# A change to a kernel

A Trainium2 kernel in raw Bass. Each change is traced through the code before it is run; then its result is given, and at the end why.

## The inputs

From the reference program:

~~~python
kernel_name = 'mk_adj_resnorm_d4_adj_256_762a5c'
~~~

The reference program's inputs, by name, type and shape:

~~~text
x: float32 [2708, 256]
adj: float32 [2708, 2708]
L0_gnn_gat_W: float32 [3, 256, 256]
L0_gnn_gat_a: float32 [3, 512, 1]
L0_gnn_edge_Wih: float32 [768, 256]
L0_gnn_edge_Whh: float32 [768, 256]
L0_gnn_edge_bih: float32 [768]
L0_gnn_edge_bhh: float32 [768]
L0_gnn_node_Wih: float32 [768, 256]
L0_gnn_node_Whh: float32 [768, 256]
L0_gnn_node_bih: float32 [768]
L0_gnn_node_bhh: float32 [768]
L1_gnn_W: float32 [256, 256]
L1_gnn_b: float32 [256]
L2_gnn_W: float32 [2, 256, 128]
L2_gnn_a: float32 [2, 256, 1]
L3_gnn_W: float32 [256, 256]
L3_gnn_a_src: float32 [4, 64]
L3_gnn_a_dst: float32 [4, 64]
L3_gnn_bias: float32 [256]
~~~

## The kernel

This version passes the check below. Parts that the changes do not touch are left out, as marked.

~~~python
from contextlib import ExitStack, contextmanager
import numpy as np
import concourse.bass as bass
from concourse import mybir
F32 = mybir.dt.float32
BF16 = mybir.dt.bfloat16
I32 = mybir.dt.int32
U8 = mybir.dt.uint8
ALU = mybir.AluOpType
ACT = mybir.ActivationFunctionType
AX_X = mybir.AxisListType.X
RMAX = bass.bass_isa.ReduceOp.max
P = 128
# ... lines 14 to 18 left out
T = -(-N // R)
TAIL = N - (T - 1) * R
RPC = 4
W = RPC * R
CW2 = RPC * R2
SIZES = (4, 4, 4, 3, 3, 4)
WIDE = 3
CH = len(SIZES)
FIRST_TILE = [sum(SIZES[:c]) for c in range(CH + 1)]
assert FIRST_TILE[CH] == T
QUADS = T // 4
LOADS = (QUADS + 1) // 2
H0, H2, H3 = 3, 2, 4
# ... lines 32 to 60 left out
        before = self.count
# ... lines 62 to 68 left out
def wid(c):
    return min(N, FIRST_TILE[c + 1] * R) - col(c)
def col(c):
    return FIRST_TILE[c] * R
def chunk_of(t):
    return max(c for c in range(CH) if FIRST_TILE[c] <= t)
def slot_of(t):
    return t - FIRST_TILE[chunk_of(t)]
def rows_in(c):
    return [kp(t) for t in range(FIRST_TILE[c], FIRST_TILE[c + 1])]
def blocks2(c):
    rows = min(CW2, N - c * CW2)
    return [min(R2, rows - r) for r in range(0, rows, R2)]
def rows_done(c):
    return min(N, CW2 * (c + 1))
def whole_after(c):
    return [t for t in range(T) if all((2 * r + 1) % N < rows_done(c) and (2 * r) % N < rows_done(c)
                                       for r in (t * R, min(N, t * R + R) - 1))
            and (2 * (t * R) // N == (2 * (min(N, t * R + R) - 1) + 1) // N or rows_done(c) == N)]
BATCH = [[t for t in whole_after(c) if c == 0 or t not in whole_after(c - 1)] for c in range(CH)]
ORDER = sum(BATCH, [])
assert sorted(ORDER) == list(range(T))
assert all(sum(len(b) for b in BATCH[:c + 1]) <= sum(len(blocks2(i)) for i in range(c + 1)) for c in range(CH))
def batch_end(b):
    return sum(len(i) for i in BATCH[:b + 1])
def wide(c):
    return min(WW, N - c * WW)
def before(m):
    return m // (T - 1) * T + m % (T - 1)
def strips_landed(n):
    return sum(16 * (H0 if j % T == T - 1 else 1) for j in range(n % 4, n + 1, 4))
def tiles_in(c):
    return len(rows_in(c))
class WideLoad:
    def __init__(self, i):
        self.i, self.buf = i, i % WIDE
        self.c, self.k = divmod(i, LOADS * 2)
        self.tiles = range(4 * self.k, min(4 * self.k + 4, T))
# ... lines 107 to 115 stand in the diff
    V, S, G, PE = nc.vector, nc.scalar, nc.gpsimd, nc.tensor
    e_rows = nc.dram_tensor("e_rows", (H0, T * R), F32).ap()
    d_rows = nc.dram_tensor("d_rows", (H0, T * R), F32).ap()
    m_rows = nc.dram_tensor("m_rows", (CH, H0 * W), F32).ap()
    r2_rows = nc.dram_tensor("r2_rows", (H2, T * R), F32).ap()
    r3_rows = nc.dram_tensor("r3_rows", (H3, T * R), F32).ap()
    adj_T = nc.dram_tensor("adj_T", (N, N), F32).ap()
    hw_rows = nc.dram_tensor("hw_rows", (N, H0 * D), F32).ap()
    heads2 = nc.dram_tensor("heads2", (H2 * N, C2), F32).ap()
    with ExitStack() as ctx:
        ARENA = 53208
        arena = ctx.enter_context(nc.sbuf_tensor("arena", [P, ARENA], F32))
        psum = ctx.enter_context(nc.psum_tensor("banks", [P, 8, 512], F32))
        top = [0]
        def sb(*shape, dt=F32):
            n = int(np.prod(shape))
            words = n if dt == F32 else (n + 1) // 2 if dt == BF16 else (n + 3) // 4
            a = arena[:, top[0]:top[0] + words]
            top[0] += words + words % 2
            assert top[0] <= ARENA, top[0]
            if dt != F32:
                a = a.bitcast(dt)[:, 0:n]
            if len(shape) > 1:
                names = "abcd"[:len(shape)]
                a = a.rearrange(f"p ({' '.join(names)}) -> p {' '.join(names)}", **dict(zip(names, shape)))
            return a
        def sem(name):
            return ctx.enter_context(nc.semaphore(name))
        ident = sb(P)
        ones = sb(P)
        zrow = sb(BANK, dt=BF16)
        xnat = sb(T, D)
        dn = sb(T)
        rowsum = sb(T)
# ... lines 150 to 170 left out
        has_neg = sb(1)
        has_neg_int = has_neg.bitcast(I32)
# ... lines 173 to 212 left out
        m_bc = sb(2, H0, W)
# ... lines 214 to 282 left out
        def bank(i, n=1):
            return psum[:, i:i + n, :].rearrange("p b n -> p (b n)")
# ... lines 285 to 298 left out
        steps = dict(A="transposed diag_ok at_ok mask_ok e21_free summed", C="relu_ok clamp_ok y_ok p_ok")
# ... lines 300 to 308 left out
        l2_scaled, l2_p, l2_mm, l2_read, l2_heads = (sem(f"l2_{s}") for s in ("scaled", "p", "mm", "read", "heads"))
# ... lines 310 to 312 left out
        den_log, nst_ok, nst_ps, nst_sb, m_out = (sem(s) for s in ("den_log", "nst_ok", "nst_ps", "nst_sb", "m_out"))
# ... lines 314 to 319 left out
        g_tps, g_tok, g_ready, g_pre, g_thok, g_tok2, g_nok = (
# ... lines 321 to 370 left out
        def head_of(n, h):
            c, t = divmod(n, T)
            if t < T - 1:
                return (E[0:R, n % 3, h, 0:wid(c)], m_bc[0:R, c % 2, h, 0:wid(c)], e_neg[0:R, h, t:t + 1], e6[0:R, h, t:t + 1])
            part = slice(h * GAP, (h + 1) * GAP)
            return E[part, n % 3, 0, 0:wid(c)], m_bc[part, c % 2, h, 0:wid(c)], e_tail[part, 1:2], e_tail[part, 0:1]
# ... lines 377 to 381 left out
        def shifts_there(eng, c):
            if c:
                eng.wait_ge(mbc_in, 16 * c)
            else:
                eng.wait_ge(nst_sb, H0)
        def h1_bank(t):
            return 4 + t % 4 if t < FIRST_TILE[CH - 1] else (1, 3, 5)[(t - FIRST_TILE[CH - 1]) % 3]
# ... lines 389 to 403 left out
        def empty(c, last, acc, width, dst):
            if not last:
                return V.tensor_copy(dst[:, FIRST_TILE[c]:FIRST_TILE[c + 1], :], acc[:, 0:tiles_in(c) * width].rearrange(
                    "p (r d) -> p r d", r=tiles_in(c)))
            nf = tiles_in(c) - 1
            V.tensor_copy(dst[:, FIRST_TILE[c]:T - 1, :], acc[:, 0:nf * width].rearrange("p (r d) -> p r d", r=nf))
            return V.tensor_copy(dst[0:TAIL, T - 1, :], acc[0:TAIL, nf * width:(nf + 1) * width])
        def wide_load(sp, i):
# ... lines 412 to 416 left out
            nf = tiles_in(ld.c) - (ld.c == CH - 1)
# ... lines 418 to 421 left out
        def row_load(sp, i):
            if i > RPC:
                sp.wait_ge(b_rowfree, i - RPC)
            load(sp, arow[0:kp(i), :], adj[i * R:i * R + kp(i), :], b_in)
        def unit_loads(sp, n):
            c, t = divmod(n, T)
            s, w = sw["C"], wid(c)
            if n >= 4:
                sp.wait_ge(s["p_ok"], n - 3)
            src = adj_T[t * R:t * R + kp(t), col(c):col(c) + w]
            if t == T - 1:
                for h in range(H0):
                    load(sp, strips[n % 4][h * GAP:h * GAP + TAIL, 0:w], src, s["blk_in"][n % 4])
                return
            load(sp, strips[n % 4][0:R, 0:w], src, s["blk_in"][n % 4])
            m = n - c
            if m >= 3:
                sp.wait_ge(s["mm_done"], before(m - 3) + 1)
            load(sp, hs[0:R, m % 3, :], hw_rows[t * R:(t + 1) * R, :], hs_in[m % 3])
# ... lines 441 to 448 left out
        def maxima_row(sp, c):
            nt = tiles_in(c)
            sp.wait_ge(nst_sb, H0 + c)
            load(sp, m_rows[c:c + 1, 0:H0 * nt * R].rearrange("a (k p) -> (a k) p", p=R), rows_s[0:H0 * nt, 0:R], m_out)
            sp.wait_ge(m_out, 16 * c)
            if c >= 2:
                sp.wait_ge(sw["C"]["relu_ok"], (H0 - 1) * T * (c - 1))
                sp.wait_ge(sw["C"]["clamp_ok"], T * (c - 1))
            load(sp, m_bc[:, c % 2, :, 0:wid(c)], m_rows[c:c + 1, 0:H0 * nt * R].rearrange(
# ... lines 458 to 469 left out
        def sp_rows(sp, k, dram, heads, bc):
            sp.wait_ge(rows[k][2], 2 if k == "d" else 1)
            load(sp, dram.rearrange("h (t p) -> (h t) p", p=R), (d_s if k == "d" else rows_s)[0:heads * T, 0:R], rows[k][3])
# ... lines 473 to 476 left out
            if k == "r3":
                for h in range(heads):
# ... lines 479 to 481 left out
        def _(sp):
# ... lines 483 to 495 left out
                load(sp, wcat2[:, kk, 0:D].rearrange("p (h f) -> p h f", h=H2), W2[:, f, :].rearrange("h k f -> k h f"),
                     late_in)
                load(sp, wcat3[:, kk, 0:D], W3[f, :], late_in)
                load(sp, w1n[:, kk, :], W1[f, :], late_in)
            load(sp, a2_bc.rearrange("p h s f -> p (h s f)"), flat(a2.rearrange("h f o -> (h f o)")), late_in)
            load(sp, a3_bc[:, 0].rearrange("p h f -> p (h f)"), flat(a_src.rearrange("h f -> (h f)")), late_in)
            load(sp, a3_bc[:, 1].rearrange("p h f -> p (h f)"), flat(a_dst.rearrange("h f -> (h f)")), late_in)
            load(sp, b1_bc, flat(b1), late_in)
            load(sp, b3_bc, flat(b3), late_in)
            diag = bass.AP(adj.tensor, 0, [[N + 1, R], [R * (N + 1), T - 1], [1, 1]])
            sp.dma_start(dn[0:R, 0:T - 1].unsqueeze(2), diag, allow_slow_non_contiguous=True).then_inc(late_in, 16)
            diag_tail = bass.AP(adj.tensor, (T - 1) * R * (N + 1), [[N + 1, TAIL], [1, 1]])
            sp.dma_start(dn[0:TAIL, T - 1:T], diag_tail, allow_slow_non_contiguous=True).then_inc(late_in, 16)
            for i in range(2, CH * LOADS * 2):
                wide_load(sp, i)
            stage_end(sp, "sp")
            def hw_store(t):
                nr = kp(t)
                sp.wait_ge(hw_first, t + 1)
                sp.wait_ge(hw_second, t + 1)
                load(sp, hw_rows[t * R:t * R + nr, :], hw_ring[0:nr, t % HWR, :], hw_out[t % HWR])
            def score_load(h):
                load(sp, e_bc[:, h, :], e_rows[h:h + 1, 0:N].partition_broadcast(P).rearrange("p a n -> p (a n)"),
                     e_rest if h else rows["e"][4])
            sp_rows(sp, "e", e_rows, H0, None)
            score_load(0)
            hw_store(0)
            sp.wait_ge(rows["d"][2], 2)
            load(sp, d_rows.rearrange("h (t p) -> (h t) p", p=R), d_s[0:H0 * T, 0:R], rows["d"][3])
            hw_store(1)
            for h in range(1, H0):
                score_load(h)
                hw_store(h + 1)
            for t in range(H0 + 1, T):
                hw_store(t)
# ... lines 531 to 539 stand in the diff
                c, t = divmod(n, T)
# ... lines 541 to 550 stand in the diff
                    sp.wait_ge(b_exp, H0 * T)
                    for i, (w, b) in enumerate(((e_Wih, e_bih), (e_Whh, e_bhh), (n_Wih, n_bih), (n_Whh, n_bhh))):
                        load(sp, g_wn[:, i], w.rearrange("(g p) k -> p g k", p=P), g_in)
                        load(sp, g_bias[:, i], b.partition_broadcast(P), g_in)
            sp.wait_ge(g_wok, 16)
            for n in range(UNITS):
                strip1(sp, n)
            stage_end(sp, "sp")
            sp_rows(sp, "r2", r2_rows, H2, r2_bc)
            outs = 0
            for c in range(CH):
                sp.wait_ge(l2_heads, H2 * sum(len(blocks2(i)) for i in range(c + 1)))
                full = sum(nr == R2 for nr in blocks2(c))
                for h in range(H2):
                    f, r0 = slice(h * C2, (h + 1) * C2), h * N + c * CW2
                    dst = heads2[r0:r0 + full * R2, :].rearrange("(t p) c -> p t c", p=R2)
                    for p0, p1 in ((0, 112), (112, R2)):
                        load(sp, dst[p0:p1], tmp[p0:p1, c * RPC:c * RPC + full, f], h2_out)
                        outs += 1
                    if full < len(blocks2(c)):
                        r1 = r0 + full * R2
                        for p0, p1 in ((0, 96), (96, blocks2(c)[-1])):
                            load(sp, heads2[r1 + p0:r1 + p1, :], tmp[p0:p1, c * RPC + full, f], h2_out)
                            outs += 1
                sp.wait_ge(h2_out, 16 * outs)
                if c:
                    sp.wait_ge(h2_back, 16 * batch_end(c - 1))
                for t in BATCH[c]:
                    load(sp, tmp2[0:kp(t), t, :], heads2.rearrange("(n g) c -> n (g c)", g=H2)[t * R:t * R + kp(t), :], h2_back)
            sp.wait_ge(l2_read, CH)
            sp.wait_ge(ln2_x, T)
            for n in range(3):
                strip3(sp, n)
            stage_end(sp, "sp")
# ... lines 585 to 612 left out
        def _(pool):
            link = Chain(pool, pool_link)
            G.memset(edge3, STEEP / 2 + 1.0).then_inc(const_ok, 1)
            G.memset(ones, 1.0)
# ... lines 617 to 641 left out
            def maxima(i, heads):
                pool.wait_ge(cm_in, i + 2)
                G.partition_all_reduce(cmax[:, 0:heads], cpart[:, 0:heads], P, RMAX).then_inc(cm_ok, 1)
# ... lines 645 to 673 left out
        def pe_project(pe, i, wcat, cols, between=None):
# ... lines 675 to 694 left out
            def node_sum(q):
# ... lines 696 to 698 left out
                return PE.matmul(bank(4)[:, 0:D], ones[0:kp(t), :], rhs, start=q == 0, stop=q == T - 1)
# ... lines 700 to 713 left out
        def pe_rows(k, src, heads, b=5):
            PE.transpose(bank(b)[0:heads * T, 0:P], src, ident[:, :]).then_inc(rows[k][1], 1)
# ... lines 716 to 718 left out
        def _(pe):
# ... lines 720 to 828 left out
            def maxima_turned(c):
                nt = tiles_in(c)
                pe.wait_ge(nst_ok, H0 + c)
                PE.transpose(bank(6)[0:H0 * nt, 0:P], nst[:, 0:H0 * nt], ident).then_inc(nst_ps, 1)
# ... lines 833 to 842 left out
            for h in range(H0):
                pe.wait_ge(nst_ok, h + 1)
                PE.matmul(bank(5 + h), ones, srow[:, 0, h * W:(h + 1) * W], start=True, stop=True).then_inc(nst_ps, 1)
            pe.wait_ge(hw_first, T)
            pe.wait_ge(hw_second, T)
            for n in range(UNITS):
# ... lines 849 to 854 left out
                elif c == 0:
# ... lines 856 to 861 left out
                                            E[0:R, n % 3, h, 0:wid(c)], start=t == 0 and h == 0, stop=False)
                        else:
                            ins = PE.matmul(bank(2 * (c % 2) + f)[:, 0:wid(c)], hs_tail[0:STACK, f * P:(f + 1) * P],
                                            E[0:STACK, n % 3, 0, 0:wid(c)], start=False, stop=True)
                ins.then_inc(s["mm_done"], 1)
                if t == 17 and c + 1 < CH:
                    maxima_turned(c + 1)
                if c == CH - 1 and 2 <= t < 18:
                    weights_turned(t - 2)
            pe.wait_ge(g_wok, 16)
            def gate_transposes(t):
                if t >= 2:
                    pe.wait_ge(g_tok, t - 1)
                for kk in range(KD):
                    ins = PE.transpose(bank(4 + t % 2)[:, kk * P:kk * P + kp(t)], xnat[0:kp(t), t, kk * P:(kk + 1) * P],
                                       ident[0:kp(t), 0:kp(t)])
                ins.then_inc(g_tps, 1)
            gate_transposes(0)
            pe.wait_ge(s["acc_free"], CH)
            for t in range(T):
                nr = kp(t)
                if t + 1 < T:
                    gate_transposes(t + 1)
                pe.wait_ge(g_tok, t + 1)
                for g in range(2):
                    if t:
                        pe.wait_ge(g_pre, 2 * t + g - 1)
                    wi, wh = g_wT[:, 2 * g], g_wT[:, 2 * g + 1]
                    rz, nh = bank(2 * g)[0:nr], bank(2 * g + 1)[0:nr]
                    for kk in range(KD):
                        X, Hh = (supT, esT)[g][:, kk, t * R:t * R + nr], sT[:, t % 2, kk, 0:nr]
                        PE.matmul(rz, X, wi[:, kk, 0:2 * D], start=kk == 0, stop=False)
                        PE.matmul(rz, Hh, wh[:, kk, 0:2 * D], start=False, stop=kk == 1)
                        PE.matmul(nh[:, 0:D], X, wi[:, kk, 2 * D:3 * D], start=kk == 0, stop=False, skip_group_check=True)
# ... lines 896 to 906 stand in the diff
                if chunk_of(t) == c:
                    pe.wait_ge(l1_mask, n + 1)
                for f in range(KD):
                    ins = PE.matmul(bank(2 * (c % 2) + f)[:, 0:wid(c)], xd[0:kp(t), t, f * P:(f + 1) * P],
                                    strips1[0:kp(t), n % 4, 0:wid(c)], start=t == 0, stop=t == T - 1)
                ins.then_inc(l1_mm, 1)
            def product_h1(t):
                pe.wait_ge(l1_raw, chunk_of(t) + 1)
                if h1_shared(t) is not None:
                    pe.wait_ge(l1_added, h1_shared(t) + 1)
                for kk in range(KD):
                    ins = PE.matmul(bank(h1_bank(t))[0:kp(t), 0:D], rawT1[:, kk, t * R:t * R + kp(t)], w1T[:, kk, :],
                                    start=kk == 0, stop=kk == KD - 1)
                ins.then_inc(l1_h1, 1)
            for n in range(UNITS):
                c, t = divmod(n, T)
                products_1(n)
                if c and 2 <= t < 2 + tiles_in(c - 1):
                    product_h1(FIRST_TILE[c - 1] + t - 2)
            pe.wait_ge(l1_added, FIRST_TILE[CH - 1])
            pe_project(pe, 1, wcat2, D + 2 * H2, lambda: [product_h1(t) for t in range(FIRST_TILE[CH - 1], T)])
            stage_end(pe, "pe")
            pe.wait_ge(fg_ok, 1)
            pe_rows("r2", smalls[:, 6, 0:H2 * T], H2)
            pe.wait_ge(l2_scaled, 1)
            for n in range(UNITS):
                c, t = divmod(n, T)
                b0 = 3 * (c % 2)
                if t == 0:
                    if c >= 2:
                        pe.wait_ge(l2_read, c - 1)
                    begun = set()
                for h in range(H2):
                    pe.wait_ge(l2_p, n * H2 + h + 1)
# ... lines 941 to 994 left out
        def act_project(act, i, between={}):
            xt_ps, xt_ok, proj_ps, proj_ok = projs[i]
            order = ORDER if i == 2 else range(T)
            for q, t in enumerate(order):
# ... lines 999 to 1003 left out
                S.copy(xT[:, q % 2, :, 0:kp(t)], psT[q % 2][:, 0:D].rearrange("p (k n) -> p k n", k=KD)[:, :, 0:kp(t)]
                       ).then_inc(xt_ok, 1)
            if i:
                act.wait_ge(sum_ps, i)
                S.copy(sum_bc, bank(4)[:, 0:D]).then_inc(sum_ok, 1)
        def act_rows(act, k, heads):
            act.wait_ge(rows[k][1], 2 if k == "d" else 1)
            dst, b = (d_s, 4) if k == "d" else (rows_s, 5)
            S.copy(dst[0:heads * T, :], bank(b)[0:heads * T, 0:P]).then_inc(rows[k][2], 1)
        def act_copy_sweep(act):
            s = sw["A"]
            def supports(c):
                act.wait_ge(s["mm_done"], (c + 1) * T)
                S.copy(supT[:, :, col(c):col(c) + wid(c)], bank(2 * (c % 2), 2).rearrange("p (f n) -> p f n", f=KD)[:, :, 0:wid(c)]
                       ).then_inc(s["acc_free"], 1)
            for n in range(UNITS):
# ... lines 1020 to 1024 left out
                S.copy(AT[0:kp(t), n % 4, 0:wid(c)], psT[n % 2][0:kp(t), 0:wid(c)]).then_inc(s["at_ok"], 1)
# ... lines 1026 to 1034 left out
        def _(act):
            for g in range(PAIRS):
                act.wait_ge(projs[0][0], g + 1)
                w = kp(2 * g) + kp(2 * g + 1)
                S.copy(supT[:, :, 2 * g * R:2 * g * R + w], psT[g % 2].rearrange("p (k n) -> p k n", k=KD)[:, :, 0:w]
                       ).then_inc(projs[0][1], 1)
            for c in range(-(-N // W)):
                lo, hi = c * W, min(N, c * W + W)
                act.wait_ge(u_mm, c + 1)
                S.copy(u_rows[:, lo:hi], bank(c % 2)[0:2 * H0, 0:hi - lo]).then_inc(u_sb, 1)
# ... lines 1045 to 1047 left out
            def node_copy(t):
# ... lines 1049 to 1051 left out
                S.copy(xT[:, t % 2, :, 0:kp(t)], psT[t % 2][:, 0:D].rearrange("p (k n) -> p k n", k=KD)[:, :, 0:kp(t)]
                       ).then_inc(xt_ok, 1)
            def second_part(t):
                act.wait_ge(proj_ps, t + 1)
                if t >= HWR:
                    act.wait_ge(hw_out[t % HWR], 16 * (t // HWR))
                S.copy(hw_ring[0:kp(t), t % HWR, BANK:H0 * D], bank(2 * (t % 3) + 1)[0:kp(t), 0:H0 * D - BANK]).then_inc(hw_second, 1)
            def node_step(t):
                if t + 1 < T:
                    node_copy(t + 1)
                second_part(t)
            node_copy(0)
            node_copy(1)
            all_here(act, "act")
            s = sw["C"]
            negative = act.value_load(has_neg_int[0:1, 0:1])
            def weights(i, h, general):
                j = place(i, h)
                if general:
                    for q in range(4):
                        act.wait_ge(gen_free, j * 4 + q + 1)
                        if j < FIRST and q == 0:
                            load(act, arow, adj[i * R:(i + 1) * R, :], gen_in)
                        load(act, d_bc, d_rows[h:h + 1, q * (N // 4):(q + 1) * (N // 4)].partition_broadcast(P).rearrange(
                            "p a n -> p (a n)"), gen_in)
                act.wait_ge(b_negm, j + 1)
                S.activation(srow[0:kp(i), j % 2, :], srow[0:kp(i), j % 2, :], ACT.Exp, bias=negm[0:kp(i), h, i:i + 1],
                             accum_out=den[0:kp(i), h, i:i + 1]).then_inc(b_exp, 1)
            def denominators(c):
                nt = tiles_in(c)
                act.wait_ge(b_exp, H0 * (FIRST_TILE[c] + nt))
                S.activation(lden[:, 0:H0 * nt].rearrange("p (h t) -> p h t", h=H0), den[:, :, FIRST_TILE[c]:FIRST_TILE[c] + nt], ACT.Ln,
                             scale=float(H0)).then_inc(den_log, 1)
            def maxima_out(c):
                nt = tiles_in(c)
                act.wait_ge(nst_ps, H0 + c)
                S.copy(rows_s[0:H0 * nt, :], bank(6)[0:H0 * nt, 0:P]).then_inc(nst_sb, 1)
            def distances(n, general):
# ... lines 1090 to 1096 stand in the diff
                if n < 3:
                    for q in range(max(0, 2 * n - 1), 2 * n + 1):
                        act.wait_ge(hw_out[q], 16 * len(range(q, T, HWR)))
                if t == T - 1 and c == 0:
# ... lines 1101 to 1107 stand in the diff
                act.wait_ge(s["clamp_ok"], n + 1)
                e = E[0:R, n % 3, :, 0:wid(c)] if t < T - 1 else E[0:STACK, n % 3, 0, 0:wid(c)]
                S.activation(e, e, ACT.Exp, scale=-1.0).then_inc(s["y_ok"], 1)
            def weights_copied(n):
                i, kk, g0 = n // 4, n // 2 % 2, 3 * (n % 2)
                act.wait_ge(g_wps, n + 1)
                S.copy(g_wT[:, i, kk, g0 * P:(g0 + 3) * P], bank(4 + n % 2)[:, 0:3 * P]).then_inc(g_wok, 1)
            def sums(c):
                act.wait_ge(s["mm_done"], (c + 1) * T)
                S.copy(esT[:, :, col(c):col(c) + wid(c)], bank(2 * (c % 2), 2).rearrange("p (f n) -> p f n", f=KD)[:, :, 0:wid(c)]
                       ).then_inc(s["acc_free"], 1)
            def all_units(general):
                second_part(0)
                act_rows(act, "e", H0)
                act_rows(act, "d", H0)
                for t in range(1, EARLY):
                    node_step(t)
                if general:
                    act.wait_ge(rows["d"][3], 16)
                for h in range(H0):
                    for i in range(RPC):
                        j = place(i, h)
                        for t in beside(j):
                            if t < T - 1:
                                node_step(t)
                        weights(i, h, general)
# ... lines 1134 to 1154 stand in the diff
                    if c == CH - 1 and 4 <= t < 20:
                        weights_copied(t - 4)
                    if n + 1 < UNITS and general:
                        distances(n + 1, general)
                sums(CH - 1)
            with act.If(negative != 0):
                all_units(True)
            with act.Else():
                all_units(False)
            def roots(b):
                cols = slice(*BATCHES[b])
                act.wait_ge(ln_var, b + 1)
                S.activation(rstd[:, cols], rstd[:, cols], ACT.Sqrt).then_inc(ln_std, 1)
            def scaled_rows(t):
                act.wait_ge(ln0_x, t + 1)
                S.activation(xd[0:kp(t), t, :], xnat[0:kp(t), t, :], ACT.Copy, scale=rowsum[0:kp(t), t:t + 1]).then_inc(ln0_xd, 1)
            def gate_copy(t):
                act.wait_ge(g_tps, t + 1)
                if t >= 2:
                    act.wait_ge(g_ready, 2 * t - 2)
                S.copy(sT[:, t % 2, :, 0:kp(t)], bank(4 + t % 2)[:, 0:D].rearrange("p (i n) -> p i n", n=P)[:, :, 0:kp(t)]
                       ).then_inc(g_tok, 1)
            gate_copy(0)
            act.wait_ge(deg_in, 1)
            S.activation(degs, degs, ACT.Sqrt).then_inc(deg_out, 1)
            for t in range(T):
                nr = kp(t)
                for lo, hi in BATCHES[1:]:
                    if t == lo + 2:
                        roots(BATCHES.index((lo, hi)) - 1)
                for g in range(2):
                    if g and t + 1 < T:
                        gate_copy(t + 1)
                    act.wait_ge(g_pre, 2 * t + g + 1)
                    S.activation(g_th[0:nr], g_rz[0:nr], ACT.Tanh, scale=0.5).then_inc(g_thok, 1)
                    act.wait_ge(g_tok2, 2 * t + g + 1)
                    S.activation(g_n[0:nr], g_t[0:nr], ACT.Tanh).then_inc(g_nok, 1)
                    for k in normed_at(t, g):
                        scaled_rows(k)
            roots(2)
            for k in left_over():
                scaled_rows(k)
            def roots_1(c):
                act.wait_ge(ln_var, len(BATCHES) + c + 1)
                cols = slice(FIRST_TILE[c], FIRST_TILE[c + 1])
                S.activation(rstd[:, cols], rstd[:, cols], ACT.Sqrt).then_inc(ln_std, 1)
            for c in range(CH):
                act.wait_ge(l1_mm, (c + 1) * T)
                S.copy(rawT1[:, :, col(c):col(c) + wid(c)], bank(2 * (c % 2), 2).rearrange("p (f n) -> p f n", f=KD)[:, :, 0:wid(c)]
                       ).then_inc(l1_raw, 1)
                if c < CH - 1:
                    roots_1(c)
# ... lines 1207 to 1212 stand in the diff
            act_rows(act, "r2", H2)
            def heads_out(c):
                act.wait_ge(l2_read, c + 1)
                for r, nr in enumerate(blocks2(c)):
                    for h in range(H2):
                        k = r * H2 + h
                        o = tmp[0:nr, c * RPC + r, h * C2:(h + 1) * C2]
                        S.activation(o, o, ACT.Copy, scale=dd2[0:nr, k // 3, k % 3:k % 3 + 1]).then_inc(l2_heads, 1)
            def elus(b):
                act.wait_ge(h2_back, 16 * batch_end(b))
                lo = batch_end(b - 1)
                for k, t in enumerate(BATCH[b], lo):
                    S.activation(tmp[0:kp(t), k, :], tmp2[0:kp(t), t, :], ACT.Relu, scale=-1.0).then_inc(act_own, 1)
                act.wait_ge(act_own, batch_end(b))
                for k, t in enumerate(BATCH[b], lo):
                    S.activation(tmp2[0:kp(t), t, :], tmp2[0:kp(t), t, :], ACT.Relu).then_inc(elu_pos, 1)
                for k, t in enumerate(BATCH[b], lo):
                    S.activation(tmp[0:kp(t), k, :], tmp[0:kp(t), k, :], ACT.Exp, scale=-1.0).then_inc(elu_exp, 1)
            def roots_2(b):
                act.wait_ge(ln_var, LN1 + b + 1)
                for t in BATCH[b]:
                    ins = S.activation(rstd[:, t:t + 1], rstd[:, t:t + 1], ACT.Sqrt)
                ins.then_inc(ln_std, 1)
            for c in range(CH):
                heads_out(c)
                if c < CH - 1:
                    elus(c)
                if c < CH - 2:
                    roots_2(c)
            act_project(act, 2, {2: lambda: roots_2(CH - 2), 6: lambda: elus(CH - 1), 12: lambda: roots_2(CH - 1)})
            stage_end(act, "act")
            factors(1, H3)
            act_rows(act, "r3", H3)
            for nr, ts in FULL:
                ins = S.copy(g3[0:nr, ts], smalls[0:nr, 5, 0:H3 * T].rearrange("p (h t) -> p t h", h=H3)[:, ts].unsqueeze(
# ... lines 1248 to 1261 left out
            def masked(n):
# ... lines 1263 to 1266 left out
                S.activation(mask3[0:kp(t), n % 3, 0:wide(c)], strips3[0:kp(t), n % 3, 0:wide(c)], ACT.Relu,
                             bias=ones[0:kp(t), 0:1], scale=-1.0).then_inc(l3_mask, 1)
            def chunk_out(c):
# ... lines 1270 to 1272 left out
                for k in range(RAW3):
                    S.copy(rawT3[:, k, 0:wide(c)], bank(2 * k, 2)[:, 0:wide(c)]).then_inc(l3_read, 1)
# ... lines 1275 to 1330 left out
        def _(dve):
# ... lines 1332 to 1362 left out
            def row_sums(ld):
# ... lines 1364 to 1370 left out
                nf = tiles_in(ld.c) - (ld.c == CH - 1)
                ins = V.tensor_reduce(rpart[0:R, FIRST_TILE[ld.c]:FIRST_TILE[ld.c] + nf, ld.k], ablk[0:R, ld.buf, 0:nf, 0:ld.width], AX_X, ALU.add)
# ... lines 1373 to 1378 left out
            for n in range(UNITS):
# ... lines 1380 to 1390 left out
                if c == 1 and t in (6, 9, 13, 17):
                    late_vectors((6, 9, 13, 17).index(t))
# ... lines 1393 to 1420 left out
            def row_head(i, h, general):
                j, nr = place(i, h), kp(i)
                bias = mbias_first[:, i] if i < RPC else mbias
                if h == 0 and i >= RPC:
                    dve.wait_ge(b_diag, i - RPC + 1)
                    link(V.tensor_scalar(mbias[0:nr, :], arow[0:nr, :], 0.0, NEG, ALU.is_equal, ALU.mult))
                    if not general:
                        dve.sem_inc(b_rowfree, 1)
                if j >= 2:
                    dve.wait_ge(b_exp, j - 1)
                sl = j % 2
                link(V.tensor_tensor_reduce(out=srow[0:nr, sl, :], in0=bias[0:nr, :], in1=e_bc[0:nr, h, :], scale=1.0,
                                            scalar=3 * NEG, op0=ALU.add, op1=ALU.max, accum_out=mrow[0:nr, sl:sl + 1]))
                if general:
                    for q in range(4):
                        cols = slice(q * (N // 4), (q + 1) * (N // 4))
                        dve.wait_ge(gen_in, 16 * (gen_loads(j) + q + (2 if j < FIRST else 1)))
                        glink(V.scalar_tensor_tensor(d_bc[0:nr], arow[0:nr, cols], 0.0, d_bc[0:nr], ALU.is_lt, ALU.mult))
                        glink(V.tensor_tensor(srow[0:nr, sl, cols], srow[0:nr, sl, cols], d_bc[0:nr], ALU.add))
                        dve.sem_inc(gen_free, 1)
                    glink(V.tensor_reduce(mrow[0:nr, sl:sl + 1], srow[0:nr, sl, :], AX_X, ALU.max))
                V.tensor_scalar(negm[0:nr, h, i:i + 1], mrow[0:nr, sl:sl + 1], -1.0, None, ALU.mult).then_inc(b_negm, 1)
                if general and h == H0 - 1 and i >= RPC:
                    dve.sem_inc(b_rowfree, 1)
            def shifts(c):
                nt = tiles_in(c)
                dve.wait_ge(b_negm, H0 * (FIRST_TILE[c] + nt))
                dve.wait_ge(den_log, c + 1)
                flat = lambda a: a[:, 0:H0 * nt].rearrange("p (h t) -> p h t", h=H0)
                ins = V.tensor_tensor(flat(nst), flat(lden), negm[:, :, FIRST_TILE[c]:FIRST_TILE[c] + nt], ALU.subtract)
                if c:
                    ins.then_inc(nst_ok, 1)
                    return
                link(ins)
                for h in range(H0):
# ... lines 1456 to 1463 stand in the diff
                w = wid(c)
                if t == 0:
                    shifts_there(dve, c)
                if n >= 3:
                    dve.wait_ge(s["mm_done"], n - 2)
                dve.wait_ge(s["blk_in"][n % 4], strips_landed(n))
                for h in range(H0):
                    if t < T - 1:
                        part, step = slice(0, R), e_step[0:R, h, t:t + 1]
                    else:
                        part = slice(h * GAP, (h + 1) * GAP)
                        step = e_tail[part, 2:3]
                    ins = V.tensor_scalar(head_of(n, h)[0], strips[n % 4][part, 0:w], 0.0, step, ALU.is_lt, ALU.mult)
                ins.then_inc(gen_arg, 1)
                dve.wait_ge(gen_arg, 2 * n + 1)
                for h in range(H0):
                    out, source, _, _ = head_of(n, h)
                    ins = V.tensor_tensor(out, source, out, ALU.subtract)
                ins.then_inc(gen_arg, 1)
            def clamped(n, general):
                c, t = divmod(n, T)
# ... lines 1485 to 1495 stand in the diff
                for g in range(2):
                    V.tensor_tensor(g_brz[:, g], g_bias[:, 2 * g, 0:2 * D], g_bias[:, 2 * g + 1, 0:2 * D], ALU.add)
                    V.tensor_copy(g_bnh[:, g, 0:D], g_bias[:, 2 * g, 2 * D:])
                    V.tensor_copy(g_bnh[:, g, D:], g_bias[:, 2 * g + 1, 2 * D:])
            def weighted(n):
                c, t = divmod(n, T)
                w = wid(c)
                dve.wait_ge(s["blk_in"][n % 4], strips_landed(n))
                dve.wait_ge(s["y_ok"], n + 1)
                if t < T - 1:
                    e, a = E[0:R, n % 3, :, 0:w], strips[n % 4][0:R, 0:w].unsqueeze(1).to_broadcast([R, H0, w])
                else:
                    e, a = E[0:STACK, n % 3, 0, 0:w], strips[n % 4][0:STACK, 0:w]
                V.tensor_tensor(e, e, a, ALU.mult).then_inc(s["p_ok"], 1)
            def all_units(general):
                for t in range(EARLY):
                    first_part(t)
                dve.wait_ge(rows["e"][4], 16)
                for h in range(H0):
                    if h == 1:
                        dve.wait_ge(e_rest, 16 * (H0 - 1))
                    for i in range(RPC):
                        row_head(i, h, general)
                        for t in beside(place(i, h)):
                            first_part(t)
                shifts(0)
# ... lines 1522 to 1529 stand in the diff
                        arguments(n + 1)
                        clamped(n + 1, general)
                    weighted(n)
                    if n + 1 < UNITS and not general:
                        clamped(n + 1, general)
                    if c == CH - 1 and t == 6:
                        gate_biases()
                    if n == 8:
                        dve.wait_ge(tail_in, 16 * 3 * H0)
                        V.tensor_scalar(e_tail[:, 1:2], e_tail[:, 0:1], -1.0, None, ALU.mult).then_inc(tail_ready, 1)
                        dve.wait_ge(tail_ready, 1)
# ... lines 1541 to 1547 stand in the diff
                    dve.sem_inc(gen_free, 1)
                    all_units(True)
            with dve.Else():
                all_units(False)
            zero = smalls[:, 7, 0:T]
            for nr, ts in FULL:
                ins = V.tensor_tensor(rowsum[0:nr, ts], rowsum[0:nr, ts], dn[0:nr, ts], ALU.add)
            link(ins)
            link(V.tensor_scalar(zero, rowsum, 0.0, None, ALU.is_equal))
            dve.sem_inc(deg_in, 1)
            dve.wait_ge(deg_out, 1)
            link(V.tensor_tensor(rowsum, rowsum, zero, ALU.add))
            link(V.reciprocal(rowsum, rowsum))
            link(V.tensor_scalar(zero, zero, -1.0, 1.0, ALU.mult, ALU.add))
            link(V.tensor_tensor(rowsum, rowsum, zero, ALU.mult))
            for nr, ts in FULL:
                ins = V.tensor_scalar(dflag[0:nr, ts], dn[0:nr, ts], 1.0, 0.0, ALU.add, ALU.is_gt)
            link(ins)
            def variances(b):
                lo, hi = BATCHES[b]
                for t in range(lo, hi):
                    ins = V.bn_aggr(mv[0:kp(t), t, :], bnst[0:kp(t), t, :])
                link(ins)
                full = slice(lo, min(hi, T - 1))
                ins = V.tensor_scalar(rstd[0:R, full], mv[0:R, full, 1], EPS, None, ALU.add)
                if hi == T:
                    ins = V.tensor_scalar(rstd[0:TAIL, T - 1:T], mv[0:TAIL, T - 1:T, 1], EPS, None, ALU.add)
                ins.then_inc(ln_var, 1)
            def normed_0(t):
                for b, (lo, hi) in enumerate(BATCHES):
                    if t == lo:
                        dve.wait_ge(ln_std, b + 1)
                        link(V.reciprocal(rstd[:, lo:hi], rstd[:, lo:hi]))
                x = xnat[0:kp(t), t, :]
                V.tensor_scalar(x, x, mv[0:kp(t), t, 0:1], rstd[0:kp(t), t:t + 1], ALU.subtract, ALU.mult).then_inc(ln0_x, 1)
# ... lines 1583 to 1595 left out
            for t in range(T):
                nr = kp(t)
                X = xnat[0:nr, t, :]
                for g in range(2):
                    dve.wait_ge(g_ready, 2 * t + g + 1)
                    V.tensor_tensor(g_rz[0:nr], bank(2 * g)[0:nr], g_brz[0:nr, g], ALU.add)
                    V.tensor_tensor(g_nh[0:nr], bank(2 * g + 1)[0:nr], g_bnh[0:nr, g], ALU.add).then_inc(g_pre, 1)
                    dve.wait_ge(g_pre, 2 * t + g + 1)
                    if g == 0 and t:
                        link(stats(t - 1))
                    if g == 1 and t in [hi for _, hi in BATCHES]:
                        variances([hi for _, hi in BATCHES].index(t))
# ... lines 1608 to 1636 left out
            def variances_1(c):
                tiles = range(FIRST_TILE[c], FIRST_TILE[c + 1])
# ... lines 1639 to 1644 left out
            def normed_1(t):
                c = chunk_of(t)
                if t == FIRST_TILE[c]:
                    dve.wait_ge(ln_std, len(BATCHES) + c + 1)
                    r = rstd[:, FIRST_TILE[c]:FIRST_TILE[c + 1]]
# ... lines 1650 to 1652 left out
            for n in range(begun, UNITS):
                c, t = divmod(n, T)
                masks(n)
                if c and 3 <= t < 3 + tiles_in(c - 1):
                    ins = tile1(FIRST_TILE[c - 1] + t - 3)
                    if t == 2 + tiles_in(c - 1):
                        link(ins)
                        variances_1(c - 1)
                if c and 12 <= t < 12 + tiles_in(c - 1):
                    normed_1(FIRST_TILE[c - 1] + t - 12)
            for t in range(FIRST_TILE[CH - 1], T):
# ... lines 1664 to 1666 left out
            def last_normed():
                for t in range(FIRST_TILE[CH - 1], T):
                    normed_1(t)
            def factors(i, heads, own, oth):
                sm = lambda j: smalls[:, j, 0:heads * T].rearrange("p (h t) -> p h t", h=heads)
# ... lines 1672 to 1676 left out
                link(V.tensor_reduce(cpart[0:R, 0:heads], sm(0)[0:R, :, 0:T - 1], AX_X, ALU.max))
                V.tensor_tensor(cpart[0:TAIL, 0:heads], cpart[0:TAIL, 0:heads], sm(0)[0:TAIL, :, T - 1], ALU.max
                                ).then_inc(cm_in, 1)
                dve.wait_ge(cm_ok, i + 2)
                cb = cmax[:, 0:heads].unsqueeze(2).to_broadcast([P, heads, T])
# ... lines 1682 to 1860 left out
~~~

## The check

Each version is built for the chip and then run in the instruction-level simulator with its race detector on. The run must end, and the outputs must be finite and agree with the reference within bounds. A version can fail by a data race, a semaphore race, a deadlock, NaN or inf, wrong values, a read of memory that it has not written, or a refusal by the build. The simulator fills memory that was never written with NaN and refuses most reads of bytes that still belong to an earlier tile.

## Change 1, to the kernel above

~~~diff
--- before.py
+++ after.py
@@ -107,9 +107,16 @@
         self.width = sum(kp(t) for t in self.tiles)
         self.units_after = self.c * T + self.tiles[-1] + 1
         self.landed = sum(16 if j // (LOADS * 2) < CH - 1 else 32 for j in range(self.buf, i + 1, WIDE))
+ROWS = (range(4, 8), range(8, 12), range(12, 16), range(16, 19), range(19, T), range(0))
 def side_slot(c, t):
-    if c + 1 < CH and t // 4 < tiles_in(c + 1):
-        return FIRST_TILE[c + 1] + t // 4, t % 4
+    heads = H0 * len(ROWS[c])
+    if heads == 4 * H0:
+        slots = [4 * (j // H0) + j % H0 + (c == 0) for j in range(heads)]
+    else:
+        slots = [j * 13 // 8 for j in range(heads)]
+    if t in slots:
+        j = slots.index(t)
+        return ROWS[c][j // H0], j % H0
     return None, 3
 def build(nc, x, adj, gat_W, gat_a, e_Wih, e_Whh, e_bih, e_bhh, n_Wih, n_Whh, n_bih, n_bhh,
           W1, b1, W2, a2, W3, a_src, a_dst, b3, out):
@@ -531,9 +538,10 @@
             for i in range(HWR):
                 sp.wait_ge(hw_out[i], 16 * len(range(i, T, HWR)))
             sp.wait_ge(b_negm, FIRST)
-            for n in range(3):
+            for n in range(2):
                 unit_loads(sp, n)
             row_load(sp, RPC)
+            unit_loads(sp, 2)
             sp.wait_ge(rows["d"][3], 16)
             tail_loads(sp)
             for n in range(3, UNITS):
@@ -541,10 +549,10 @@
                 unit_loads(sp, n)
                 if c + 1 < CH:
                     i, h = side_slot(c, t)
-                    if h == 0 and t:
+                    if h == 0 and i != ROWS[c][0]:
                         row_load(sp, i)
-                    if t == 17 and c + 2 < CH:
-                        row_load(sp, FIRST_TILE[c + 2])
+                    if t == 17 and len(ROWS[c + 1]):
+                        row_load(sp, ROWS[c + 1][0])
                     if t == 20:
                         maxima_row(sp, c + 1)
                 if c == CH - 2 and t == 18:
@@ -896,11 +904,13 @@
                         ins = PE.matmul(nh[:, D:2 * D], Hh, wh[:, kk, 2 * D:3 * D], start=False, stop=kk == 1,
                                         skip_group_check=True)
                     ins.then_inc(g_ready, 1)
-            pe.wait_ge(g_pre, 2 * T)
+            pe.wait_ge(g_pre, 2 * T - 1)
             def products_1(n):
                 c, t = divmod(n, T)
                 if c == 0:
                     pe.wait_ge(ln0_xd, t + 1)
+                if t == 0 and c == 1:
+                    pe.wait_ge(g_pre, 2 * T)
                 if t == 0 and c >= 2:
                     pe.wait_ge(l1_raw, c - 1)
                 pe.wait_ge(l1_in[n % 4], 16 * (n // 4 + 1))
@@ -1090,7 +1100,7 @@
                 c, t = divmod(n, T)
                 if general:
                     act.wait_ge(gen_arg, 2 * n + 2)
-                elif t == 0:
+                elif n == 1 or t == 0 and c:
                     shifts_there(act, c)
                 if n >= 3 and not general:
                     act.wait_ge(s["mm_done"], n - 2)
@@ -1101,7 +1111,13 @@
                     act.wait_ge(tail_ready, 1)
                 for h in range(H0 - 1):
                     out, source, neg, _ = head_of(n, h)
+                    if n == 0 and not general:
+                        act.wait_ge(nst_ps, h + 1)
+                        source = bank(5 + h)
                     S.activation(out, out if general else source, ACT.Relu, bias=neg).then_inc(s["relu_ok"], 1)
+            def spread_copy():
+                act.wait_ge(nst_ps, 1)
+                S.copy(m_bc[:, 0, 0, :], bank(5)).then_inc(nst_sb, 1)
             def exponentials(n):
                 c, t = divmod(n, T)
                 act.wait_ge(s["relu_ok"], (H0 - 1) * (n + 1))
@@ -1134,21 +1150,23 @@
                 denominators(0)
                 S.activation(sum_bc[:, P:P + 1], ones[:, 0:1], ACT.Exp)
                 node_step(T - 1)
-                act.wait_ge(nst_ps, 1)
-                S.copy(m_bc[:, 0, 0, :], bank(5)).then_inc(nst_sb, 1)
+                if general:
+                    spread_copy()
                 distances(0, general)
                 act.wait_ge(w1T_ok, 1)
                 S.copy(w1T.rearrange("p k f -> p (k f)"), bank(4)[:, 0:KD * D])
                 for n in range(UNITS):
                     c, t = divmod(n, T)
                     exponentials(n)
+                    if n == 0 and not general:
+                        spread_copy()
                     if n + 1 < UNITS and not general:
                         distances(n + 1, general)
                     if c and t == 2:
                         sums(c - 1)
                     if t and side_slot(c, t - 1)[1] < H0:
                         weights(*side_slot(c, t - 1), general)
-                    if c + 1 < CH and t == 4 * tiles_in(c + 1):
+                    if c + 1 < CH and t == 16:
                         denominators(c + 1)
                     if c + 1 < CH and t == 19:
                         maxima_out(c + 1)
@@ -1207,6 +1225,7 @@
             act_project(act, 1, {2: lambda: roots_1(CH - 1)})
             stage_end(act, "act")
             def factors(i, heads):
+                S.activation(has_neg[:, 0:1], ones[:, 0:1], ACT.Exp)
                 act.wait_ge(fg_in, i + 1)
                 S.activation(smalls[:, 4:7, 0:heads * T], smalls[:, 0:3, 0:heads * T], ACT.Exp).then_inc(fg_ok, 1)
             factors(0, H2)
@@ -1456,8 +1475,11 @@
                     V.tensor_tensor(srow[:, 0, h * W:(h + 1) * W].rearrange("p (t n) -> p t n", t=RPC),
                                     ident.unsqueeze(1).to_broadcast([P, RPC, P]),
                                     nst[:, h * RPC:(h + 1) * RPC].unsqueeze(2).to_broadcast([P, RPC, P]), ALU.mult).then_inc(nst_ok, 1)
+            def spread_copies(general):
                 for h in (2, 1):
                     dve.wait_ge(nst_ps, h + 1)
+                    if h == 1 and not general:
+                        dve.wait_ge(s["relu_ok"], H0 - 1)
                     V.tensor_copy(m_bc[:, 0, h, :], bank(5 + h)).then_inc(nst_sb, 1)
             def arguments(n):
                 c, t = divmod(n, T)
@@ -1485,11 +1507,14 @@
                 if general:
                     dve.wait_ge(gen_arg, 2 * n + 2)
                 else:
-                    if t == 0:
+                    if n == 1 or t == 0 and c:
                         shifts_there(dve, c)
                     if n >= 3:
                         dve.wait_ge(s["mm_done"], n - 2)
                 out, source, _, score = head_of(n, H0 - 1)
+                if n == 0 and not general:
+                    dve.wait_ge(nst_ps, H0)
+                    source = bank(5 + H0 - 1)
                 V.tensor_scalar(out, out if general else source, score, 0.0, ALU.subtract, ALU.max).then_inc(s["clamp_ok"], 1)
             def gate_biases():
                 dve.wait_ge(g_in, 128)
@@ -1522,8 +1547,11 @@
                 for q in range(HWR):
                     dve.wait_ge(hw_out[q], 16 * len(range(q, T, HWR)))
                 if general:
+                    spread_copies(general)
                     arguments(0)
                 clamped(0, general)
+                if not general:
+                    spread_copies(general)
                 for n in range(UNITS):
                     c, t = divmod(n, T)
                     if n + 1 < UNITS and general:
@@ -1541,7 +1569,7 @@
                     i, h = side_slot(c, t)
                     if h < H0:
                         row_head(i, h, general)
-                    if c + 1 < CH and t == 4 * tiles_in(c + 1):
+                    if c + 1 < CH and t == 16:
                         shifts(c + 1)
             with link.either():
                 with dve.If(negative != 0):
~~~

### Trace

1. Hunks in order.
- `ROWS`/`side_slot`: re-times which row and head is processed at (c, t).
- SP prologue: `row_load(sp, RPC)` now precedes `unit_loads(sp, 2)`.
- SP loop: rows come from `ROWS`; touches `arow`, `b_in`, `b_rowfree`.
- PE gates: wait on `g_pre` becomes 2T-1, with 2T at c=1, t=0; banks 0-3.
- ACT distances: the m wait moves to n=1; unit 0 reads banks 5 and 6.
- `spread_copy`: ACT copies bank 5 to `m_bc`, incrementing `nst_sb`, now after `exponentials(0)`.
- ACT and DVE: `denominators` and `shifts` always at t=16.
- ACT `factors`: an extra Exp writes `has_neg`.
- DVE: `spread_copies` split out of `shifts`; `clamped(0)` reads bank 7.

2. Slots by hand. SIZES (4,4,4,3,3,4) gives FIRST_TILE 0,4,8,12,15,18,22 and T=22, with H0=3. c=0 has 12 heads, at slots 1,2,3,5,6,7,9,10,11,13,14,15. c=1 and c=2 use 0,1,2,4,5,6,8,9,10,12,13,14. c=3 and c=4 have 9 heads, with `j * 13 // 8` = 0,1,3,4,6,8,9,11,13. c=5 has none and returns (None, 3), so `h < H0` is false. Rows 4..21 appear once each, in ascending order, three heads each.

3. Are a chunk's rows complete when `denominators(c + 1)` runs? Rows finished after c=0..4 reach 7, 11, 15, 18, 21. Chunks 1..5 need rows through 7, 11, 14, 17, 21. The latest slot is 15, so ACT's `weights` runs at t=16, and its lines stand ahead of `if c + 1 < CH and t == 16`. The `b_exp` wait therefore counts increments already issued on the same queue. For c=2 it asks for 45 where 48 arrive, which a ge wait accepts.

4. Could t=16 cycle? DVE `shifts(c + 1)` at t=16 waits on `den_log` from ACT's t=16. ACT there needs `clamp_ok` n+1, produced in DVE iteration 15, plus `mm_done` 15 (within c=0) for `distances(17)`, which rests on `p_ok` of units up to 14. None of these lies behind `shifts`. PE turns the maxima at t=17, ACT copies at 19 and SP stores at 20, all later. For three-tile chunks the move from 12 to 16 still precedes these.

5. SP row loads. Prologue: row 4. c=0: the t=1 slot is row 4 itself and lies before the loop's start at n=3; rows 5, 6, 7 load at t=5, 9, 13; t=17 loads row 8. c=1 and c=2 load their second to fourth rows at 4, 8, 12, and row 12 or 16 at 17. c=3: 17 and 18 at t=4 and 9, and row 19 at 17. c=4: 20 and 21 at 4 and 9; `len(ROWS[5])` is 0, so nothing more. Each row loads once.

6. Can `b_rowfree` stall SP for ever? `row_load(5)` wants 1. Without negatives DVE gives it in `row_head(4, 0)` at n=1; in the general path, after head 2 at n=3. SP at n=5 has already issued strips 0 to 5, and DVE iteration 3 needs at most strip 4. The tightest later case is c=3: row 16's last head at t=3, row 17 loaded at t=4; DVE iteration 3 needs the next strip, t=4, issued before that row load. No cycle. The early load of row 4 still stands after `sp.wait_ge(b_negm, FIRST)`, and `unit_loads(2)` waits on nothing.

7. In the general path `row_head` at t needs ACT DMAs from ACT iteration t+1. ACT there first needs `clamp_ok` t+2, which DVE gives by `clamped(n + 1)` earlier in iteration t. `distances(n + 1)` stands last in ACT's body, so nothing blocks.

8. Unit 0 from PSUM: is each bank written first? PE's matmul into `bank(5 + h)` increments `nst_ps` in order. ACT waits h+1 for banks 5 and 6, and DVE waits 3 for bank 7. W is 512, so the bank and E's `wid(0)` both have 512 columns and R = P. One PSUM input each to an activation and a tensor_scalar is legal; the Trainium skill's PSUM page allows both engines to read.

9. Could two engines meet in one bank? Per the Trainium skill's PSUM page, even two reads of a bank and quadrant by different engines collide. Bank 5: ACT Relu, then ACT copy. Bank 7: DVE clamp, then DVE copy. Bank 6: ACT Relu head 1, then the DVE copy, held by `dve.wait_ge(s["relu_ok"], H0 - 1)`; two increments mean both heads completed. PE writes bank 5 before ACT's wait is met, then 6 and 7, which are other banks while bank 5 is read. PE's next write to bank 6 is `maxima_turned(1)` at t=17, behind `nst_ok` from DVE, long after its copy.

10. Deadlock around the copies? ACT: `distances(0)`, `exponentials(0)` (needs `clamp_ok` 1), `spread_copy`, `distances(1)` (needs `nst_sb` 3). DVE: `clamped(0)`, copies (need `relu_ok` 2), `weighted(0)` (needs `y_ok` 1), `clamped(1)` (needs `nst_sb` 3). The chain runs forward. Both readers of `m_bc` wait at n=1 for all three copies, including the same-engine reads. In the general path the copies precede `arguments(0)`, whose `shifts_there` waits for 3, and ACT's copy precedes `distances(0)`.

11. `srow[:, 0]` holds the spread diagonals. `row_head(4, 0)` at n=1 overwrites a row buffer, but DVE has by then passed `nst_ps` 3. ACT now starts E slot 0 while DVE may still write the other diagonals. E's relation to `hw_ring` is covered by the remaining `hw_out` waits; E's allocation is left out, so another alias cannot be judged. Producers of `e_neg` are also unprinted; any DVE write before `shifts(0)` is ordered through `nst_ok` and `nst_ps`.

12. Gates: count 2T-1 is met after t=21, g=0, whose reads were banks 0 and 1. The outstanding g=1 reads banks 2 and 3. `products_1` for c=0 writes banks 0 and 1 only; n=22 moves to 2 and 3, and `if t == 0 and c == 1` waits 2T. `product_h1` starts at c=1. From PE, DVE's last gate step needs only a `g_ready` already issued.

13. `has_neg` write: ACT's own `value_load` and DVE's branch lie a whole stage earlier, with `stage_end` and many DVE-to-ACT waits between. `ones` was set at the start. Visible code uses the loaded register, not the bytes, afterwards. The second call repeats the write on ACT, with a `stage_end` between the two calls. Left-out readers of `has_neg` cannot be checked, but the flag's purpose ends with the branch.

14. Weighing: no count, bank or order fails in the printed lines. The riskiest new access is bank 6, read by ACT and then copied by DVE, closed by the `relu_ok` wait; what remains is unseen aliasing of E. The forecast is a pass.

Verdict before the run: it passes the check (chance of passing: 87 in 100).

### Result

The version passed the check.

## Why change 1 passed

A near version failed with a data race:

~~~text
PsumBankConflict: PSUM bank conflict (core 0): DVE READ(banks) and the earlier Activation READ(banks) both use PSUM bank 6, partitions 0-31, and nothing orders them: the earlier instruction is Activation instruction #349 and engine DVE is only synchronized with Activation instructions through #347.
Prior Instruction I-12290 : ACT Activation wait:S[nst_ps]>=2 out=[dt.float32@arena_set+48986:[[53208, 128], [1, 512]]] in=[dt.float32@banks_set+3072:[[4096, 128], [1, 512]], dt.float32@arena_set+23206:[[53208, 128], [1, 1]], 1, 0] func=ActivationFunctionType.Relu  update:S[C_relu_ok]++1
[cut]
~~~

From that version to this one:

~~~diff
--- before.py
+++ after.py
@@ -1476,7 +1476,9 @@
                                     ident.unsqueeze(1).to_broadcast([P, RPC, P]),
                                     nst[:, h * RPC:(h + 1) * RPC].unsqueeze(2).to_broadcast([P, RPC, P]), ALU.mult).then_inc(nst_ok, 1)
-            def spread_copies():
+            def spread_copies(general):
                 for h in (2, 1):
                     dve.wait_ge(nst_ps, h + 1)
+                    if h == 1 and not general:
+                        dve.wait_ge(s["relu_ok"], H0 - 1)
                     V.tensor_copy(m_bc[:, 0, h, :], bank(5 + h)).then_inc(nst_sb, 1)
             def arguments(n):
@@ -1546,9 +1548,9 @@
                     dve.wait_ge(hw_out[q], 16 * len(range(q, T, HWR)))
                 if general:
-                    spread_copies()
+                    spread_copies(general)
                     arguments(0)
                 clamped(0, general)
                 if not general:
-                    spread_copies()
+                    spread_copies(general)
                 for n in range(UNITS):
                     c, t = divmod(n, T)
~~~

The place that could most easily have broken is PSUM bank 6. At unit 0 without negatives, `source = bank(5 + h)` makes ACT's Relu for h=1 read it, and `spread_copies` then makes DVE copy the same bank into `m_bc`. Both engines wait on `nst_ps`, which orders each only after PE's matmul and not against the other.

The passing version holds through `dve.wait_ge(s["relu_ok"], H0 - 1)`. Unit 0 gives two increments, one per Relu. No further one can arrive before the copy, because `distances(1)` first waits for `nst_sb` 3, which counts that copy. So 2 means both Relus have completed.

The near version lacks only this wait and the `general` argument that selects it. Its message names DVE READ and Activation READ on bank 6. The Activation instruction is I-12290, waiting `nst_ps`>=2 and reading offset 3072 = 6 × 512. That is the h=1 Relu.

The rule comes from the message and agrees with the skill's PSUM page: two engines must not use one bank and quadrant unordered, even for two reads. Bank 5 is read by ACT alone and bank 7 by DVE alone. With `general` true, the Relu takes `out` instead of a bank, so no wait is needed.

On a chip. No chip run of this version is shown, and a pass in the simulator leaves that open.

The trace in hindsight. Step 9 decided it, naming ACT's bank 6 read, DVE's copy and the `relu_ok` wait. The slots, the 45 and 48 of `b_exp`, and 2T-1 = 43 recount correctly. Step 8 took R = P and W = 512 partly from left-out lines; the near message's `[53208, 128], [1, 512]` bears that out. Steps 11 and 13 left open an alias of E and other readers of `has_neg`; the pass settles both for the simulator only. The general path of steps 6, 7 and 10 is traced from the code; the near version's message names a Relu that reads a bank only with `general` false, and no printed result shows the general path running.

To carry over. When a change lets a second engine read a PSUM bank directly instead of its SBUF copy, check that a semaphore orders that read against the copying engine's read; both waiting on the producing matmul is not enough.
